# Reworked drain of the attention pipeline: last block summed in two query halves, with the tail of every engine unrolled and the final stores split

A Trainium2 kernel in raw Bass, reviewed for correctness before it was run.

## The reference

~~~python
import numpy as np
import jax
import jax.numpy as jnp
def _softmax(x, axis=-1):
    return jax.nn.softmax(x, axis=axis)
def _gelu(x):
    return jax.nn.gelu(x, approximate=True)
def _silu(x):
    return jax.nn.silu(x)
def _sigmoid(x):
    return jax.nn.sigmoid(x)
def _layernorm(x, axis=-1, eps=1e-05):
    m = jnp.mean(x, axis=axis, keepdims=True)
    v = jnp.var(x, axis=axis, keepdims=True)
    return (x - m) / jnp.sqrt(v + eps)
def _scatter_add(tgt, idx, src, axis=0):
    return tgt.at[idx].add(src)
def _segment_sum(src, seg, n):
    return jax.ops.segment_sum(src, seg, n)
kernel_name = 'mk_prb_d1_jaxref_r8_0d6f52'
def setup_inputs(seed: int=0):
    np.random.seed(seed)
    _w = jnp.asarray
    def _L0_attn_setup():
        import jax, jax.numpy as jnp
        import numpy as np
        DIM_IN, DIM_K, DIM_V, N_QUERY = (128, 128, 128, 8)
        def _kaiming_uniform(key, shape):
            fan_in = shape[-2] if len(shape) > 1 else shape[-1]
            gain = 1.0 / np.sqrt(3.0)
            bound = gain * np.sqrt(3.0 / fan_in)
            return jax.random.uniform(key, shape, jnp.float32, -bound, bound)
        key = jax.random.key(seed)
        kx, kq, kk, kv, ko = jax.random.split(key, 5)
        x = jax.random.normal(kx, (4, 256, DIM_IN), dtype=jnp.float32)
        proj_q = _kaiming_uniform(kq, (N_QUERY, DIM_IN, DIM_K))
        proj_k = _kaiming_uniform(kk, (DIM_IN, DIM_K))
        proj_v = _kaiming_uniform(kv, (DIM_IN, DIM_V))
        proj_o = _kaiming_uniform(ko, (N_QUERY, DIM_IN, DIM_V))
        return {'x': x, 'proj_q': proj_q, 'proj_k': proj_k, 'proj_v': proj_v, 'proj_o': proj_o}
    _L0_attn_in = _L0_attn_setup()
    def _L0_ffn_setup():
        import jax, jax.numpy as jnp
        import numpy as np
        A, M, H = (4, 128, 128)
        E, N = (8, 512)
        key = jax.random.key(seed)
        kx, k1, k2 = jax.random.split(key, 3)
        x = jax.random.normal(kx, (A, M, H), dtype=jnp.float32)
        w1 = jax.random.normal(k1, (E, H, N), dtype=jnp.float32) * 0.02
        w2 = jax.random.normal(k2, (E, N, H), dtype=jnp.float32) * 0.02
        return {'x': x, 'w1': w1, 'w2': w2}
    _L0_ffn_in = _L0_ffn_setup()
    _d = {'L0_attn_x': _L0_attn_in['x'], 'L0_attn_proj_q': _L0_attn_in['proj_q'], 'L0_attn_proj_k': _L0_attn_in['proj_k'], 'L0_attn_proj_v': _L0_attn_in['proj_v'], 'L0_attn_proj_o': _L0_attn_in['proj_o'], 'L0_ffn_w1': _L0_ffn_in['w1'], 'L0_ffn_w2': _L0_ffn_in['w2']}
    _x0 = _d['L0_attn_x']
    _d['L0_attn_x'] = jax.random.normal(jax.random.fold_in(jax.random.key(seed), 1), (8, 1024, 128), dtype=_x0.dtype)
    del _x0
    return _d
def reference(L0_attn_x, L0_attn_proj_q, L0_attn_proj_k, L0_attn_proj_v, L0_attn_proj_o, L0_ffn_w1, L0_ffn_w2):
    def _L0_attn_ref(x, proj_q, proj_k, proj_v, proj_o):
        import jax, jax.numpy as jnp
        import numpy as np
        DIM_IN, DIM_K, DIM_V, N_QUERY = (128, 128, 128, 8)
        def _kaiming_uniform(key, shape):
            fan_in = shape[-2] if len(shape) > 1 else shape[-1]
            gain = 1.0 / np.sqrt(3.0)
            bound = gain * np.sqrt(3.0 / fan_in)
            return jax.random.uniform(key, shape, jnp.float32, -bound, bound)
        Q = jnp.einsum('bnd,hdk->bhnk', x, proj_q)
        K = jnp.einsum('bmd,dk->bmk', x, proj_k)
        V = jnp.einsum('bmd,dv->bmv', x, proj_v)
        logits = jnp.einsum('bhnk,bmk->bhnm', Q, K)
        weights = jax.nn.softmax(logits, axis=-1)
        O = jnp.einsum('bhnm,bmv->bhnv', weights, V)
        Y = jnp.einsum('bhnv,hdv->bnd', O, proj_o)
        return Y
    def _L0_ffn_ref(x, w1, w2):
        import jax, jax.numpy as jnp
        import numpy as np
        A, M, H = (4, 128, 128)
        E, N = (8, 512)
        mid = jnp.einsum('amh,ehn->aemn', x, w1)
        out = jnp.einsum('aemn,enh->amh', mid, w2)
        return out
    x = L0_attn_x
    xn = _layernorm(x, axis=-1)
    x = x + _L0_attn_ref(xn, L0_attn_proj_q, L0_attn_proj_k, L0_attn_proj_v, L0_attn_proj_o) + _L0_ffn_ref(xn, L0_ffn_w1, L0_ffn_w2)
    return x
_drawn_inputs = setup_inputs
def setup_inputs(seed=0):
    import zlib
    import numpy as np
    out = dict(_drawn_inputs(seed))
    spreads = {}
    factors = {}
    for name, (base, spread) in spreads.items():
        noise = np.random.default_rng([zlib.crc32(name.encode()), seed]).standard_normal(out[name].shape)
        drawn = base * np.exp(spread * noise) if base else spread * noise
        out[name] = jnp.asarray(drawn.astype(out[name].dtype))
    for name, factor in factors.items():
        out[name] = (out[name] * factor).astype(out[name].dtype)
    return out
~~~

## The kernel before

This version passed the check below.

Parts that the change does not touch are left out, as marked.

~~~python
import math
import concourse.bass as bass
from concourse import mybir
from contextlib import ExitStack
F32, F16, U32 = mybir.dt.float32, mybir.dt.float16, mybir.dt.uint32
ALU = mybir.AluOpType
ACT = mybir.ActivationFunctionType
AX_X, AX_XY = mybir.AxisListType.X, mybir.AxisListType.XY
P = 128
EPS = 1e-5
TINY = 2.0 ** -100
EXPONENT = 0x7F800000
LOG_BOOST = math.log(16.0)
def attention_ffn(nc, x, wq, wk, wv, wo, w1, w2, out):
    B, N, D = x.shape
    H = wq.shape[0]
    E, _, M = w1.shape
    assert D == P and N == 1024 and H == 8 and M == 512
    NT = N // P
    HT = NT // 2
    TILES = B * NT
    PAIRS = B * H
    BLOCKS = 2 * PAIRS
    UNITS = 4 * BLOCKS
    PERIODS = UNITS + 9
    MC = M // P
    YW = P + 2
    BANK = 512
    SB = 6
    PR = 4
    RING = 12
    KEEP = 3 * NT
    AHEAD = NT + 2
    FIRST_TILES = ((0, HT), (HT, HT), (NT, AHEAD - NT))
# ... lines 35 to 37 left out
    with ctx:
        def sb(name, shape, dt):
            return ctx.enter_context(nc.sbuf_tensor(name, shape, dt))
        def pb(name, shape, dt=F32):
            return ctx.enter_context(nc.psum_tensor(name, shape, dt))
        def sem(name):
            return ctx.enter_context(nc.semaphore(name))
# ... lines 45 to 72 left out
        g_lo = sb("g_lo", [P, 2, BANK], F16)
        key_max = sb("key_max", [P, 2, P], F16)
        minus_max = sb("minus_max", [P, 2, P], F16)
        pr32 = sb("pr32", [P, PR, N], F32)
        pr_hi = sb("pr_hi", [P, RING, N], F16)
        pr_lo = sb("pr_lo", [P, RING, N], F16)
        t_hi = sb("t_hi", [P, BANK], F16)
        t_lo = sb("t_lo", [P, BANK], F16)
        recip = sb("recip", [P, 2, 2], F32)
        y_tmp = sb("y_tmp", [P, 2, 2, D], F32)
        ffn_tmp = sb("ffn_tmp", [P, D], F32)
        w1_sb = sb("w1_sb", [P, E, M], F32)
        w2_sb = sb("w2_sb", [P, E, MC, D], F32)
        w1T = sb("w1T", [P, E, M], F32)
        wkv = sb("wkv", [P, 2, P], F32)
        wkvT = sb("wkvT", [P, 2 * P], F32)
        wq_first = sb("wq_first", [P, H], F32)
        boost = sb("boost", [P, 1], F32)
        wq_sb = pr32[:, 0, :].rearrange("p (h k) -> p h k", h=H)
# ... lines 92 to 107 left out
            sem(n) for n in ("ln_stats", "ln_mean", "ln_var", "ln_rstd", "ln_xn32", "ln_hi", "xn_ready"))
        xT_ps, xT_ready = sem("xT_ps"), sem("xT_ready")
        g_ps, g_hi_ready, g_lo_ready = sem("g_ps"), sem("g_hi_ready"), sem("g_lo_ready")
        high_done, keys_max, turned, max_found, rowed, bias_ready = (
            sem(n) for n in ("high_done", "keys_max", "turned", "max_found", "rowed", "bias_ready"))
        scores_ready, exp_done, p_hi_ready, p_lo_ready = (
            sem(n) for n in ("scores_ready", "exp_done", "p_hi_ready", "p_lo_ready"))
        pv_done, t_hi_ready, t_lo_ready = sem("pv_done"), sem("t_hi_ready"), sem("t_lo_ready")
        y_ps, y_recip, y_scaled, y_added = sem("y_ps"), sem("y_recip"), sem("y_scaled"), sem("y_added")
        ffn_ps, ffn_scaled, ffn_added = sem("ffn_ps"), sem("ffn_scaled"), sem("ffn_added")
        w1_turned, w1_evacuated, f_ps, f_copied = (
            sem(n) for n in ("w1_turned", "w1_evacuated", "f_ps", "f_copied"))
        stored = sem("stored")
        block = ctx.enter_context(nc.Block())
        def x_hi(tile, count=1):
            return xT[:, 0, (tile % KEEP) * P:(tile % KEEP + count) * P]
        def x_lo(tile, count=1):
            return xT[:, 1, (tile % KEEP) * P:(tile % KEEP + count) * P]
        def batch_tile(k):
            return (k // (2 * H)) * NT
        def query_tile(k):
            return batch_tile(k) + (k % 2) * HT
        def head(k):
            return (k // 2) % H
        def bank(u, half):
            at = (2 * u + half) % SB
            return s_ps[:, at * BANK:(at + 1) * BANK]
# ... lines 135 to 137 left out
        a_ps = s_ps[:, 4 * BANK:6 * BANK]
        def c_ps(half):
            return s_ps[:, (2 + half) * BANK:(3 + half) * BANK]
        def first_turned(first):
            return (t_ps[:, BANK:2 * BANK] if first == 0 else s_ps[:, 3 * BANK:4 * BANK]).bitcast(F16)
        def summing(n):
            return (n + 1) // 4 - 2
        def sum_bank(k):
            return t_ps[:, (k % 2) * BANK:(k % 2 + 1) * BANK]
        W1_BANK, FOLD_BANK = 0, 1
        FOLDS = {4: 0, 5: 1}
# ... lines 149 to 166 left out
        def turn_tile(n):
            pair, at = divmod(n, 8)
            if n == 4:
                return NT
            return pair + NT if at == 0 and pair >= 1 and pair + NT < TILES else None
        def ln_slot(tile):
            return AHEAD + tile % 2
        def ln_tile(pair):
            return pair + AHEAD if 0 <= pair and pair + AHEAD < TILES else None
        def projected(k):
            return bank(4 * (k - 1) + 2, 1) if k >= 1 else sum_bank(0)
        def head_part(k, g):
            return bank(4 * k + 12 + g, 1)
        SPREAD = {5: 1, 9: 2}
        def amax_row(n):
            return bank(0, 0)[0:1, 0:P] if n is None else bank(n + 1, 0)[0:1, 0:P]
        def amax_spread_ps(n):
            return bank(0, 1)[:, 0:1] if n is None else bank(n + 2, 0)[:, 0:1]
        def ffn_part(n):
            return bank(n + 1, 0)[:, 0:D]
        F_CENTRED = 7
# ... lines 188 to 190 left out
        def _(sp):
            sp.dma_start(wkv[:, 0, :], wk).then_inc(kv_in, 16)
            sp.dma_start(wkv[:, 1, :], wv).then_inc(kv_in, 16)
            sp.dma_start(xacc[:, 0:HT, :], x_tiles[:, 0:HT, :]).then_inc(x_in[0], 16)
            sp.dma_start(xacc[:, HT:NT, :], x_tiles[:, HT:NT, :]).then_inc(x_in[1], 16)
            sp.dma_start(wo_sb, wo.rearrange("h d v -> d h v")).then_inc(o_in, 16)
            sp.dma_start(xacc[:, NT:AHEAD, :], x_tiles[:, NT:AHEAD, :]).then_inc(x_in[2], 16)
            sp.dma_start(w1_sb[:, :, :], w1.rearrange("e h n -> h e n")).then_inc(w1_in, 16)
            sp.dma_start(xacc[:, AHEAD:2 * NT, :], x_tiles[:, AHEAD:2 * NT, :]).then_inc(x_in[3], 16)
            sp.dma_start(w2_sb[:, :, :, :], w2.rearrange("e (c p) d -> p e c d", p=P)).then_inc(w2_in, 16)
            sp.dma_start(xacc[:, 2 * NT:TILES, :], x_tiles[:, 2 * NT:TILES, :]).then_inc(x_in[4], 16)
            for b in range(B):
                for half in range(2):
                    k = 2 * (b * H + H - 1) + half
                    first = query_tile(k)
                    sp.wait_ge(ffn_added, first + HT)
                    sp.wait_ge(y_added, 2 * k + 2)
                    sp.dma_start(out_tiles[:, first:first + HT, :], xacc[:, first:first + HT, :]).then_inc(stored, 16)
            sp.wait_ge(stored, 16 * 2 * B)
        @block.gpsimd
        def _(pool):
            pool.memset(ident[:, :], 0.0).then_inc(consts, 1)
            pool.memset(minus_half[:, :], -0.5).then_inc(consts, 1)
            pool.wait_ge(consts, 1)
            pool.affine_select(out=ident[:, :], in_=ident[:, :], compare_op=ALU.not_equal, fill=1.0,
                               base=0, pattern=[[-1, P]], channel_multiplier=1).then_inc(consts, 1)
            pool.wait_ge(consts, 3)
            pool.tensor_copy(centre[:, :], ident[:, :]).then_inc(consts, 1)
# ... lines 219 to 222 left out
            def first_rstd(g):
                first, count = FIRST_TILES[g]
                pool.wait_ge(ln_var, g + 1)
                pool.tensor_tensor(rstd[:, first:first + count], var_eps[:, first:first + count],
                                   minus_half[:, 0:count], ALU.pow).then_inc(ln_rstd, count)
            def xn_low(tile, row, tiles):
                pool.wait_ge(ln_hi, tile + tiles)
# ... lines 230 to 232 left out
                pool.tensor_tensor(xn_lo[:, at:at + tiles, 1:D], xn32[:, row:row + tiles, 1:D],
                                   xn_hi[:, at:at + tiles, 1:D], ALU.subtract).then_inc(xn_ready, tiles)
            first_rstd(0)
            first_rstd(1)
# ... lines 237 to 239 left out
            def normalise_next(tile):
# ... lines 241 to 244 left out
                pool.tensor_scalar(xn32[:, 0, 1:D], xacc[:, tile, 1:D], mean_var[:, slot, 0:1],
                                   rstd[:, slot:slot + 1], ALU.subtract, ALU.mult).then_inc(ln_xn32, 1)
            def p_low(u):
                pool.wait_ge(p_hi_ready, u + 1)
                pool.tensor_tensor(pr_lo[:, u % RING, :], pr32[:, u % PR, :], pr_hi[:, u % RING, :], ALU.subtract)\
                    .then_inc(p_lo_ready, 1)
            def add_head(k, g, ffn_adds):
                tile = query_tile(k) + 2 * g
                acc = xacc[:, tile:tile + 2, :]
                if ffn_adds >= 1:
                    pool.wait_ge(ffn_added, ffn_adds)
                if k >= 1 or g >= 1:
                    pool.wait_ge(y_added, 2 * k + g)
                pool.wait_ge(y_scaled, 2 * k + g + 1)
                pool.tensor_tensor(acc, acc, y_tmp[:, g, :, :], ALU.add).then_inc(y_added, 1)
            def add_ffn(tile, head_adds):
                acc = xacc[:, tile, :]
                pool.wait_ge(y_added, head_adds)
                pool.wait_ge(ffn_scaled, tile + 1)
                pool.tensor_tensor(acc, acc, ffn_tmp[:, :], ALU.add).then_inc(ffn_added, 1)
            head_adds = ffn_adds = 0
            for n in range(PERIODS + 1):
                k, at = divmod(n, 4)
                if n == 2:
                    xn_low(NT, NT, AHEAD - NT)
                if 1 <= n < UNITS:
                    p_low(n - 1)
                if at == 0 and 0 <= k - 3 < BLOCKS:
                    add_head(k - 3, 0, ffn_adds)
                    head_adds += 1
                if (tile := ffn_tile(n)) is not None:
# ... lines 276 to 281 left out
                    if n % 8 == 0:
                        slot = ln_slot(tile)
                        pool.wait_ge(ln_var, tile - AHEAD + len(FIRST_TILES) + 1)
                        pool.tensor_tensor(rstd[:, slot:slot + 1], var_eps[:, slot:slot + 1], minus_half[:, 0:1], ALU.pow)\
                            .then_inc(ln_rstd, 1)
                    if n % 8 == 1:
                        normalise_next(tile)
                    if n % 8 == 4:
                        xn_low(tile, 0, 1)
        @block.scalar
        def _(act):
            act.dma_start(wq_sb, wq.rearrange("h d k -> d h k")).then_inc(q_in, 16)
            act.wait_ge(consts, 3)
            act.activation(ident16[:, :], ident[:, :], ACT.Copy).then_inc(consts, 1)
            def split_high(tile, row, tiles):
                act.wait_ge(ln_xn32, tile + tiles)
                if tile > NT:
                    act.wait_ge(ln_hi, tile)
                at = tile % KEEP
                act.activation(xn_hi[:, at:at + tiles, 1:D], xn32[:, row:row + tiles, 1:D], ACT.Copy)\
                   .then_inc(ln_hi, tiles)
            def empty_w1(e):
                act.wait_ge(w1_turned, e + 1)
                act.activation(w1T[:, e, :], sum_bank(W1_BANK), ACT.Copy).then_inc(w1_evacuated, 1)
            def high_of_a(first, count):
                heads = a_ps.rearrange("p (h k) -> p h k", h=H)[:, first:first + count, :]
                act.activation(a_hi[:, first:first + count, :], heads, ACT.Copy, scale=inv_scale[:, 0:1])\
                   .then_inc(hi_ready, 1)
            def empty_c(half):
                act.wait_ge(folded, half + 2)
                act.activation(c32[:, half * BANK:(half + 1) * BANK], c_ps(half), ACT.Copy).then_inc(c_copied, 1)
            split_high(0, 0, HT)
            split_high(HT, HT, HT)
            act.wait_ge(transposed, 3)
            act.activation(woT, s_ps[:, N:2 * N], ACT.Copy).then_inc(evacuated, 1)
            act.wait_ge(scales, 1)
            high_of_a(0, 1)
            def g_high(k):
                act.wait_ge(g_ps, k + 1)
                act.activation(g_hi[:, k % 2, :], projected(k), ACT.Copy).then_inc(g_hi_ready, 1)
            def exponentials(u):
                act.wait_ge(scores_ready, u + 1)
                if u >= PR:
                    act.wait_ge(p_lo_ready, u - PR + 1)
                act.activation(pr32[:, u % PR, :], both_banks(u), ACT.Exp, bias=boost[:, 0:1], scale=scale[:, 0:1])\
                   .then_inc(exp_done, 1)
            def p_high(u):
                act.wait_ge(exp_done, u + 1)
                if u >= RING:
                    act.wait_ge(pv_done, (u - RING) // 4 + 1)
                act.activation(pr_hi[:, u % RING, :], pr32[:, u % PR, :], ACT.Copy).then_inc(p_hi_ready, 1)
            def t_high(k):
                act.wait_ge(pv_done, k + 1)
                if k >= 1:
                    act.wait_ge(y_ps, 2 * k)
                act.activation(t_hi[:, :], sum_bank(k), ACT.Copy).then_inc(t_hi_ready, 1)
            g_high(0)
            empty_c(0)
            high_of_a(1, H - 1)
            empty_c(1)
            for n in range(PERIODS):
                k, at = divmod(n, 4)
                if n < 4:
                    empty_w1(2 * n)
                if at == 1 and k + 1 < BLOCKS:
                    g_high(k + 1)
                if at == 2 and 0 <= k - 2 < BLOCKS:
                    t_high(k - 2)
                if 1 <= n <= UNITS:
                    exponentials(n - 1)
                if at == 2 and 2 <= n <= UNITS + 1:
                    p_high(n - 2)
                if at != 1 and 1 <= n <= UNITS:
                    p_high(n - 1)
                if n % 8 == 4 and (tile := ln_tile(n // 8 - 1)) is not None:
                    split_high(tile, 0, 1)
                if n == 7:
                    act.wait_ge(scales, 2)
                    act.activation(c_hi[:, :, 0:P], c32[:, :].rearrange("p (h k) -> p h k", h=H), ACT.Copy,
                                   scale=inv_scale[:, 1:2]).then_inc(hi_ready, 1)
        @block.tensor
        def _(pe):
            def three_pass(dst, lhs_hi, lhs_lo, rhs_hi, rhs_lo, start=True, stop=True):
                pe.matmul(dst, lhs_hi, rhs_hi, start=start, stop=False)
                pe.matmul(dst, lhs_hi, rhs_lo, start=False, stop=False)
                return pe.matmul(dst, lhs_lo, rhs_hi, start=False, stop=stop)
            def keep_going(count):
                for n in range(count):
                    pe.matmul(sum_bank(0).rearrange("p (n c) -> p n c", c=P), ident16[:, :],
                              ident16[:, :].unsqueeze(1).to_broadcast([P, 4, P]), start=True, stop=True)
# ... lines 372 to 374 left out
            for n in range(2):
                last = pe.matmul(t_ps[:, n * P:(n + 1) * P], wkv[:, n, :], centre[:, :], start=True, stop=True)
            last.then_inc(transposed, 1)
            pe.wait_ge(q_in, 16)
            for h in range(H):
                last = pe.transpose(s_ps[:, h * P:(h + 1) * P], wq_sb[:, h, :], ident[:, :])
            last.then_inc(transposed, 1)
            pe.wait_ge(kv_ready, 1)
            keep_going(5)
            pe.wait_ge(evacuated, 1)
            for h in range(H):
                last = pe.matmul(a_ps[:, h * P:(h + 1) * P], wqT[:, h, :], wkvT[:, 0:P], start=True, stop=True)
            last.then_inc(folded, 1)
            pe.wait_ge(o_in, 16)
            for h in range(H):
                last = pe.transpose(s_ps[:, N + h * P:N + (h + 1) * P], wo_sb[:, h, :], ident[:, :])
            last.then_inc(transposed, 1)
            def fold_c(half):
                pe.wait_ge(evacuated, 2)
                if half == 1:
                    pe.wait_ge(xT_ready, NT)
                pe.matmul(c_ps(half), wkvT[:, P:2 * P], woT[:, half * BANK:(half + 1) * BANK], start=True, stop=True)\
                  .then_inc(folded, 1)
            def turn_tiles(first):
                pe.wait_ge(xn_ready, first + HT)
                if first:
                    pe.wait_ge(evacuated, 2)
                for t in range(first, first + HT):
                    at = (t - first) * 2 * P
                    pe.transpose(first_turned(first)[:, at:at + P], xn_hi[:, t, :], ident16[:, :])
                    last = pe.transpose(first_turned(first)[:, at + P:at + 2 * P], xn_lo[:, t, :], ident16[:, :])
                last.then_inc(xT_ps, 1)
            def row_of_amax(weight, n):
                pe.wait_ge(amax_ready, weight + 1)
# ... lines 409 to 428 left out
            def high_pass(u, half):
# ... lines 430 to 464 left out
                if half == 1:
                    last.then_inc(high_done, 1)
            def low_passes(u):
                k, j = divmod(u, 4)
                pe.wait_ge(bias_ready, u + 1)
                if j == 0:
                    pe.wait_ge(g_lo_ready, k + 1)
                for t in range(NT):
# ... lines 473 to 475 left out
                    last = pe.matmul(dst, x_lo(batch_tile(k) + t), g_hi[:, k % 2, j * P:(j + 1) * P],
                                     start=False, stop=True, skip_group_check=True)
                last.then_inc(scores_ready, 1)
            def turn_keys_max(u):
                pe.wait_ge(keys_max, u + 1)
                if u >= 1:
                    pe.wait_ge(bias_ready, u)
                if u == 7:
                    pe.wait_ge(f_copied, 1)
# ... lines 485 to 487 left out
            def max_to_row(u):
# ... lines 489 to 491 left out
                if u % 4 == 2 and summing(u) >= 0:
                    pe.wait_ge(t_lo_ready, summing(u) + 1)
                pe.matmul(maxima_row(u), minus_max[:, u % 2, :], ident16[:, :], start=True, stop=True)\
                  .then_inc(rowed, 1)
            def weigh(k, t, first, rest):
# ... lines 497 to 500 left out
                if first:
                    if t == 0:
                        pe.wait_ge(p_lo_ready, 4 * k + 4)
                        if k >= 2:
                            pe.wait_ge(t_lo_ready, k - 1)
                        pe.wait_ge(bias_ready, min(4 * k + 6, UNITS))
                        if k == 1:
                            pe.wait_ge(f_copied, 1)
                    pe.matmul(dst, xn_hi[:, tile, :], p_hi, start=t == 0, stop=False)
                if rest:
                    pe.matmul(dst, xn_hi[:, tile, :], p_lo, start=False, stop=False)
                    done = pe.matmul(dst, xn_lo[:, tile, :], p_hi, start=False, stop=t == NT - 1)
                    if t == NT - 1:
                        done.then_inc(pv_done, 1)
            def fold_ffn(e):
                if e == 0:
                    pe.wait_ge(w2_in, 16)
                    pe.wait_ge(w1_evacuated, E)
                    pe.wait_ge(max_found, 4)
                    pe.wait_ge(bias_ready, 3)
                for c in range(MC):
                    last = pe.matmul(sum_bank(FOLD_BANK)[:, 0:D], w1T[:, e, c * P:(c + 1) * P], w2_sb[:, e, c, :],
                                     start=e == 0 and c == 0, stop=e == E - 1 and c == MC - 1)
                if e == E - 1:
                    last.then_inc(f_ps, 1)
            def chunk(n, place, first=True, rest=True):
                if n < 4 and rest:
                    turn_w1(2 * n + place)
                if n in FOLDS and rest:
                    for e in range(2):
                        fold_ffn(4 * FOLDS[n] + 2 * place + e)
                k, t = summing(n), 2 * ((n + 1) % 4) + 1 + place
                if t == NT:
                    k, t = k + 1, 0
                if 0 <= k < BLOCKS:
                    weigh(k, t, first, rest)
            def head_out(k, g):
                c_h, c_l = c_hi[:, head(k), :], c_lo[:, head(k), :]
                dst = head_part(k, g)
                for q in range(2):
                    cols = slice((2 * g + q) * P, (2 * g + q + 1) * P)
                    last = three_pass(dst[:, q * 256:q * 256 + YW], t_hi[:, cols], t_lo[:, cols], c_h, c_l)
                last.then_inc(y_ps, 1)
            def small_products(n):
                k, at = divmod(n, 4)
# ... lines 546 to 558 left out
                if at == 3 and 0 <= k - 2 < BLOCKS:
                    if k == 2:
                        pe.wait_ge(weights_ready, 3)
                    pe.wait_ge(t_lo_ready, k - 1)
                    if k >= 3:
                        pe.wait_ge(y_scaled, 2 * (k - 2))
                    head_out(k - 2, 0)
                if (tile := ffn_tile(n)) is not None:
                    pe.wait_ge(weights_ready, 4)
                    three_pass(ffn_part(n), x_hi(tile), x_lo(tile), f_hi[:, :], f_lo[:, :]).then_inc(ffn_ps, 1)
                if (tile := turn_tile(n)) is not None:
                    pe.wait_ge(xn_ready, tile + 1)
                    pe.transpose(turned_part(n)[:, 0:P], xn_hi[:, tile % KEEP, :], ident16[:, :])
                    pe.transpose(turned_part(n)[:, P:2 * P], xn_lo[:, tile % KEEP, :], ident16[:, :]).then_inc(xT_ps, 1)
                if at == 0 and 0 <= k - 3 < BLOCKS:
                    head_out(k - 3, 1)
            keep_going(8)
            row_of_amax(0, None)
            turn_tiles(0)
            spread_amax(0, None)
            keep_going(5)
            pe.wait_ge(weights_ready, 1)
            project(0)
            turn_tiles(HT)
            fold_c(0)
            for n in range(PERIODS):
                at = n % 4
                if n < UNITS:
                    high_pass(n, 0)
                if 1 <= n <= UNITS and at != 3:
                    max_to_row(n - 1)
                if n < UNITS:
                    high_pass(n, 1)
                if 1 <= n <= UNITS and at == 3:
                    max_to_row(n - 1)
                if n == 0:
                    fold_c(1)
                chunk(n, 0)
                small_products(n)
                if 1 <= n <= UNITS:
                    low_passes(n - 1)
                if at == 2:
                    chunk(n, 1, rest=False)
                if n < UNITS:
                    turn_keys_max(n)
                chunk(n, 1, first=at != 2)
        @block.vector
        def _(dve):
            dve.memset(xn_hi[:, :, 0:1], 1.0).then_inc(slot_set, 1)
            dve.memset(xn_lo[:, :, 0:1], 0.0).then_inc(slot_set, 1)
            dve.memset(boost[:, :], LOG_BOOST).then_inc(slot_set, 1)
            dve.memset(c_hi[:, :, P:YW], 0.0).then_inc(slot_set, 1)
            dve.memset(c_lo[:, :, P:YW], 0.0).then_inc(slot_set, 1)
            dve.memset(minus_max[:, :, :], 0.0).then_inc(slot_set, 1)
            dve.wait_ge(slot_set, 6)
            dve.memset(c_hi[0:1, :, P:P + 1], 1.0).then_inc(slot_set, 1)
            dve.memset(ones_row[:, :], 1.0).then_inc(slot_set, 1)
            dve.wait_ge(slot_set, 8)
            def tile_mean(slot):
                dve.bn_aggr(mean_var[:, slot, :], stats[:, slot, :]).then_inc(ln_mean, 1)
            def normalise(tile, slot, row):
                dve.tensor_scalar(xn32[:, row, 1:D], xacc[:, tile, 1:D], mean_var[:, slot, 0:1],
                                  rstd[:, slot:slot + 1], ALU.subtract, ALU.mult).then_inc(ln_xn32, 1)
            def split_high(tile, row, tiles):
                dve.wait_ge(ln_xn32, tile + tiles)
                dve.wait_ge(ln_hi, tile)
                at = tile % KEEP
                dve.tensor_copy(xn_hi[:, at:at + tiles, 1:D], xn32[:, row:row + tiles, 1:D]).then_inc(ln_hi, tiles)
            def find_amax(n, source):
                dve.tensor_reduce(amax[:, n:n + 1], source, AX_X, ALU.max, apply_absolute_value=True)\
# ... lines 629 to 632 left out
            def power_of_two(weight, n):
# ... lines 634 to 636 left out
                dve.tensor_scalar(scale[:, weight:weight + 1].bitcast(U32), amax_floor[:, weight:weight + 1].bitcast(U32),
                                  EXPONENT, None, ALU.bitwise_and).then_inc(scales_a, 1)
                dve.wait_ge(scales_a, 2 * weight + 2)
                dve.reciprocal(inv_scale[:, weight:weight + 1], scale[:, weight:weight + 1]).then_inc(scales, 1)
                dve.wait_ge(scales, weight + 1)
            def low_of_a(first, count):
                heads = a_ps.rearrange("p (h k) -> p h k", h=H)[:, first:first + count, :]
                dve.wait_ge(hi_ready, 1 if first == 0 else 2)
                dve.scalar_tensor_tensor(out=a_lo[:, first:first + count, :], in0=heads, scalar=inv_scale[:, 0:1],
                                         in1=a_hi[:, first:first + count, :], op0=ALU.mult, op1=ALU.subtract)\
# ... lines 647 to 654 left out
            def tile_means(g):
# ... lines 656 to 660 left out
                dve.tensor_scalar_add(var_eps[:, first:first + count], mean_var[:, first:first + count, 1], EPS)\
                   .then_inc(ln_var, 1)
            def normalise_first(g, begin=0, end=HT):
                first, count = FIRST_TILES[g]
                dve.wait_ge(ln_rstd, first + count)
                for t in range(first + begin, first + min(end, count)):
                    normalise(t, t, t)
            def copy_first(first):
                dve.wait_ge(xT_ps, first // HT + 1)
                dve.tensor_copy(xT[:, :, first * P:(first + HT) * P].rearrange("p k (t c) -> p k t c", c=P),
                                first_turned(first).rearrange("p (t k c) -> p k t c", k=2, c=P)).then_inc(xT_ready, HT)
            tile_stats(0)
            wq_turned = s_ps[:, 0:N].rearrange("p (h d) -> p h d", h=H)
# ... lines 674 to 693 left out
            def g_low(k):
                dve.wait_ge(g_hi_ready, k + 1)
                dve.tensor_tensor(g_lo[:, k % 2, :], projected(k), g_hi[:, k % 2, :], ALU.subtract).then_inc(g_lo_ready, 1)
            def max_of_keys(u):
                dve.wait_ge(high_done, u + 1)
# ... lines 699 to 701 left out
                dve.wait_ge(turned, u + 1)
                dve.tensor_reduce(minus_max[:, u % 2, 0:1], maxima_turned(u), AX_X, ALU.max, negate=True)\
                   .then_inc(max_found, 1)
            def place_bias(u):
                k, j = divmod(u, 4)
                dve.wait_ge(rowed, u + 1)
                if j == 0:
                    dve.wait_ge(g_lo_ready, k + 1)
                dve.tensor_copy(g_lo[0:1, k % 2, j * P:(j + 1) * P], maxima_row(u)[0:1, :]).then_inc(bias_ready, 1)
            def p_low_last():
                u = UNITS - 1
                dve.wait_ge(p_hi_ready, u + 1)
                dve.tensor_tensor(pr_lo[:, u % RING, :], pr32[:, u % PR, :], pr_hi[:, u % RING, :], ALU.subtract)\
                   .then_inc(p_lo_ready, 1)
            def t_low(k):
                dve.wait_ge(t_hi_ready, k + 1)
                dve.tensor_tensor(t_lo[:, :], sum_bank(k), t_hi[:, :], ALU.subtract).then_inc(t_lo_ready, 1)
            def scale_head(k, g):
                count = 2 * k + g + 1
                y = head_part(k, g).rearrange("p (q c) -> p q c", c=256)
                dve.wait_ge(y_ps, count)
                dve.reciprocal(recip[:, g, :], y[:, :, P]).then_inc(y_recip, 1)
                if count > 2:
                    dve.wait_ge(y_added, count - 2)
                dve.wait_ge(y_recip, count)
                dve.scalar_tensor_tensor(out=y_tmp[:, g, :, :], in0=y[:, :, 0:D], scalar=scale[:, 1:2],
                                         in1=recip[:, g, :].unsqueeze(2).to_broadcast([P, 2, D]),
                                         op0=ALU.mult, op1=ALU.mult).then_inc(y_scaled, 1)
            def scale_ffn(n, tile):
                dve.wait_ge(ffn_ps, tile + 1)
                if tile >= 1:
                    dve.wait_ge(ffn_added, tile)
                dve.tensor_scalar(ffn_tmp[:, :], ffn_part(n), scale[:, 2:3], None, ALU.mult).then_inc(ffn_scaled, 1)
            def copy_turned(n, tile):
                at = (tile % KEEP) * P
                dve.wait_ge(xT_ps, tile - NT + 3)
                dve.tensor_copy(xT[:, :, at:at + P], turned_part(n)[:, 0:2 * P].rearrange("p (k c) -> p k c", k=2))\
                   .then_inc(xT_ready, 1)
            def between_maxima(n):
# ... lines 741 to 759 left out
                if n == 6:
                    dve.wait_ge(f_ps, 1)
                    dve.tensor_copy(f32w[:, :], sum_bank(FOLD_BANK)[:, 0:D]).then_inc(f_copied, 1)
                if n == F_CENTRED:
                    dve.wait_ge(f_ps, 2)
                    dve.tensor_copy(f32w[:, :], ffn_part(n)).then_inc(f_copied, 1)
                if n == 10:
                    dve.tensor_scalar(f_hi[:, :], f32w[:, :], inv_scale[:, 2:3], None, ALU.mult).then_inc(hi_ready, 1)
            def before_bias(n):
                pair, at = divmod(n, 8)
                if at == 0 and (tile := ln_tile(pair)) is not None:
                    if pair == 0:
                        dve.wait_ge(x_in[3], 16)
                    if tile == 2 * NT:
                        dve.wait_ge(x_in[4], 16)
                    dve.bn_stats(stats[:, ln_slot(tile), :], xacc[:, tile, :]).then_inc(ln_stats, 1)
                if at == 1 and (tile := ln_tile(pair)) is not None:
                    dve.wait_ge(ln_stats, tile + 1)
                    dve.wait_ge(ln_xn32, tile - 1)
                    tile_mean(ln_slot(tile))
                if at == 3 and (tile := ln_tile(pair)) is not None:
                    dve.wait_ge(ln_mean, tile + 1)
                    slot = ln_slot(tile)
                    dve.tensor_scalar_add(var_eps[:, slot:slot + 1], mean_var[:, slot, 1:2], EPS).then_inc(ln_var, 1)
                if n < 4:
                    dve.wait_ge(w1_turned, 2 * n + 2)
                    dve.tensor_copy(w1T[:, 2 * n + 1, :], sum_bank(W1_BANK)).then_inc(w1_evacuated, 1)
                if n == 0:
                    normalise_first(2)
# ... lines 789 to 796 left out
                if n == 8:
                    dve.wait_ge(hi_ready, 3)
                    dve.scalar_tensor_tensor(out=c_lo[:, :, 0:P], in0=c32[:, :].rearrange("p (h k) -> p h k", h=H),
                                             scalar=inv_scale[:, 1:2], in1=c_hi[:, :, 0:P],
                                             op0=ALU.mult, op1=ALU.subtract).then_inc(weights_ready, 1)
                if n == 11:
                    dve.wait_ge(hi_ready, 4)
                    dve.scalar_tensor_tensor(out=f_lo[:, :], in0=f32w[:, :], scalar=inv_scale[:, 2:3], in1=f_hi[:, :],
                                             op0=ALU.mult, op1=ALU.subtract).then_inc(weights_ready, 1)
            g_low(0)
            for n in range(PERIODS):
                if 1 <= n <= UNITS:
                    place_bias(n - 1)
                if n < UNITS:
                    max_of_keys(n)
                between_maxima(n)
                if n < UNITS:
                    find_max(n)
                before_bias(n)
                if n == UNITS + 1:
                    p_low_last()
            last = query_tile(BLOCKS - 1) + 2
            dve.wait_ge(y_scaled, 2 * BLOCKS)
            dve.wait_ge(ffn_added, TILES)
            dve.wait_ge(y_added, 2 * BLOCKS - 4)
            dve.tensor_tensor(xacc[:, last:last + 2, :], xacc[:, last:last + 2, :], y_tmp[:, 1, :, :], ALU.add)\
               .then_inc(y_added, 1)
_INS = ['L0_attn_x', 'L0_attn_proj_q', 'L0_attn_proj_k', 'L0_attn_proj_v', 'L0_attn_proj_o', 'L0_ffn_w1', 'L0_ffn_w2']
def kernel(**inputs):
    import numpy as _np
    import concourse.bacc as _bacc
    from concourse import mybir as _mybir
    from concourse.bass_utils import run_bass_kernel_spmd as _run
    nc = _bacc.Bacc("TRN2", target_bir_lowering=False, num_devices=1)
    arrays, args = {}, []
    for name in _INS:
        a = _np.ascontiguousarray(inputs[name])
        arrays[f"in_{name}_dram"] = a
        args.append(nc.dram_tensor(f"in_{name}_dram", a.shape, _mybir.dt.from_np(a.dtype), kind="ExternalInput").ap())
    shape = inputs['L0_attn_x'].shape
    args.append(nc.dram_tensor("out_0_dram", shape, _mybir.dt.float32, kind="ExternalOutput").ap())
# ... lines 838 to 841 left out
~~~

## The change

The steady loops now stop once their regular work is done, and the last block gets a hand-scheduled drain. Its weighted sum is computed in two halves of 256 queries, one in each sum bank, so that evacuating and projecting the first half overlaps summing the second. The last low part is split by keys for the same reason. The final head contribution is scaled and added straight into `xacc` on the vector engine, and the last store is divided so that its first two tiles leave earlier.

~~~diff
--- before.py
+++ after.py
@@ -21,9 +21,9 @@
     TILES = B * NT
     PAIRS = B * H
     BLOCKS = 2 * PAIRS
     UNITS = 4 * BLOCKS
-    PERIODS = UNITS + 9
+    LAST = BLOCKS - 1
     MC = M // P
     YW = P + 2
     BANK = 512
     SB = 6
@@ -78,8 +78,9 @@
         pr_lo = sb("pr_lo", [P, RING, N], F16)
         t_hi = sb("t_hi", [P, BANK], F16)
         t_lo = sb("t_lo", [P, BANK], F16)
         recip = sb("recip", [P, 2, 2], F32)
+        recip_last = sb("recip_last", [P, 2], F32)
         y_tmp = sb("y_tmp", [P, 2, 2, D], F32)
         ffn_tmp = sb("ffn_tmp", [P, D], F32)
         w1_sb = sb("w1_sb", [P, E, M], F32)
         w2_sb = sb("w2_sb", [P, E, MC, D], F32)
@@ -113,8 +114,9 @@
         scores_ready, exp_done, p_hi_ready, p_lo_ready = (
             sem(n) for n in ("scores_ready", "exp_done", "p_hi_ready", "p_lo_ready"))
         pv_done, t_hi_ready, t_lo_ready = sem("pv_done"), sem("t_hi_ready"), sem("t_lo_ready")
         y_ps, y_recip, y_scaled, y_added = sem("y_ps"), sem("y_recip"), sem("y_scaled"), sem("y_added")
+        last_added = sem("last_added")
         ffn_ps, ffn_scaled, ffn_added = sem("ffn_ps"), sem("ffn_scaled"), sem("ffn_added")
         w1_turned, w1_evacuated, f_ps, f_copied = (
             sem(n) for n in ("w1_turned", "w1_evacuated", "f_ps", "f_copied"))
         stored = sem("stored")
@@ -172,8 +174,10 @@
         def ln_slot(tile):
             return AHEAD + tile % 2
         def ln_tile(pair):
             return pair + AHEAD if 0 <= pair and pair + AHEAD < TILES else None
+        def queries(both, half):
+            return both[:, half * 2 * P:(half + 1) * 2 * P]
         def projected(k):
             return bank(4 * (k - 1) + 2, 1) if k >= 1 else sum_bank(0)
         def head_part(k, g):
             return bank(4 * k + 12 + g, 1)
@@ -198,16 +202,24 @@
             sp.dma_start(w1_sb[:, :, :], w1.rearrange("e h n -> h e n")).then_inc(w1_in, 16)
             sp.dma_start(xacc[:, AHEAD:2 * NT, :], x_tiles[:, AHEAD:2 * NT, :]).then_inc(x_in[3], 16)
             sp.dma_start(w2_sb[:, :, :, :], w2.rearrange("e (c p) d -> p e c d", p=P)).then_inc(w2_in, 16)
             sp.dma_start(xacc[:, 2 * NT:TILES, :], x_tiles[:, 2 * NT:TILES, :]).then_inc(x_in[4], 16)
+            def store(b, half, first, count, sums):
+                k = 2 * (b * H + H - 1) + half
+                tile = query_tile(k) + first
+                sp.wait_ge(ffn_added, query_tile(k) + HT)
+                if 2 * k + sums < 2 * BLOCKS:
+                    sp.wait_ge(y_added, 2 * k + sums)
+                else:
+                    sp.wait_ge(last_added, 2)
+                sp.dma_start(out_tiles[:, tile:tile + count, :], xacc[:, tile:tile + count, :]).then_inc(stored, 16)
             for b in range(B):
-                for half in range(2):
-                    k = 2 * (b * H + H - 1) + half
-                    first = query_tile(k)
-                    sp.wait_ge(ffn_added, first + HT)
-                    sp.wait_ge(y_added, 2 * k + 2)
-                    sp.dma_start(out_tiles[:, first:first + HT, :], xacc[:, first:first + HT, :]).then_inc(stored, 16)
-            sp.wait_ge(stored, 16 * 2 * B)
+                store(b, 0, 0, HT, 2)
+                if b < B - 1:
+                    store(b, 1, 0, HT, 2)
+            store(B - 1, 1, 0, 2, 1)
+            store(B - 1, 1, 2, 2, 2)
+            sp.wait_ge(stored, 16 * (2 * B + 1))
         @block.gpsimd
         def _(pool):
             pool.memset(ident[:, :], 0.0).then_inc(consts, 1)
             pool.memset(minus_half[:, :], -0.5).then_inc(consts, 1)
@@ -262,9 +274,9 @@
                 pool.wait_ge(y_added, head_adds)
                 pool.wait_ge(ffn_scaled, tile + 1)
                 pool.tensor_tensor(acc, acc, ffn_tmp[:, :], ALU.add).then_inc(ffn_added, 1)
             head_adds = ffn_adds = 0
-            for n in range(PERIODS + 1):
+            for n in range(UNITS + 2):
                 k, at = divmod(n, 4)
                 if n == 2:
                     xn_low(NT, NT, AHEAD - NT)
                 if 1 <= n < UNITS:
@@ -287,8 +299,11 @@
                     if n % 8 == 1:
                         normalise_next(tile)
                     if n % 8 == 4:
                         xn_low(tile, 0, 1)
+            add_head(LAST - 1, 0, TILES)
+            add_head(LAST - 1, 1, TILES)
+            add_head(LAST, 0, TILES)
         @block.scalar
         def _(act):
             act.dma_start(wq_sb, wq.rearrange("h d k -> d h k")).then_inc(q_in, 16)
             act.wait_ge(consts, 3)
@@ -334,13 +349,17 @@
                 act.wait_ge(pv_done, k + 1)
                 if k >= 1:
                     act.wait_ge(y_ps, 2 * k)
                 act.activation(t_hi[:, :], sum_bank(k), ACT.Copy).then_inc(t_hi_ready, 1)
+            def t_high_last(half):
+                act.wait_ge(pv_done, LAST + 1 + half)
+                act.wait_ge(y_ps, 2 * LAST - 1 + half)
+                act.activation(queries(t_hi, half), queries(sum_bank(LAST + half), half), ACT.Copy).then_inc(t_hi_ready, 1)
             g_high(0)
             empty_c(0)
             high_of_a(1, H - 1)
             empty_c(1)
-            for n in range(PERIODS):
+            for n in range(UNITS + 3):
                 k, at = divmod(n, 4)
                 if n < 4:
                     empty_w1(2 * n)
                 if at == 1 and k + 1 < BLOCKS:
@@ -358,8 +377,10 @@
                 if n == 7:
                     act.wait_ge(scales, 2)
                     act.activation(c_hi[:, :, 0:P], c32[:, :].rearrange("p (h k) -> p h k", h=H), ACT.Copy,
                                    scale=inv_scale[:, 1:2]).then_inc(hi_ready, 1)
+            for half in range(2):
+                t_high_last(half)
         @block.tensor
         def _(pe):
             def three_pass(dst, lhs_hi, lhs_lo, rhs_hi, rhs_lo, start=True, stop=True):
                 pe.matmul(dst, lhs_hi, rhs_hi, start=start, stop=False)
@@ -511,8 +532,25 @@
                     pe.matmul(dst, xn_hi[:, tile, :], p_lo, start=False, stop=False)
                     done = pe.matmul(dst, xn_lo[:, tile, :], p_hi, start=False, stop=t == NT - 1)
                     if t == NT - 1:
                         done.then_inc(pv_done, 1)
+            def weigh_last(slot):
+                half = slot // 4
+                units = slice((4 * LAST) % RING + 2 * half, (4 * LAST) % RING + 2 * half + 2)
+                dst = queries(sum_bank(LAST + half), half).rearrange("p (j c) -> p j c", j=2)
+                if slot % 4 == 0:
+                    pe.wait_ge(t_lo_ready, LAST - 1 + half)
+                if slot == 0:
+                    pe.wait_ge(bias_ready, UNITS)
+                for t in (2 * (slot % 4), 2 * (slot % 4) + 1):
+                    tile = (batch_tile(LAST) + t) % KEEP
+                    p_hi, p_lo = pr_hi[:, units, t * P:(t + 1) * P], pr_lo[:, units, t * P:(t + 1) * P]
+                    pe.wait_ge(p_lo_ready, UNITS - 2 if half == 0 else UNITS + t // HT)
+                    pe.matmul(dst, xn_hi[:, tile, :], p_hi, start=t == 0, stop=False)
+                    pe.matmul(dst, xn_hi[:, tile, :], p_lo, start=False, stop=False)
+                    done = pe.matmul(dst, xn_lo[:, tile, :], p_hi, start=False, stop=t == NT - 1)
+                    if t == NT - 1:
+                        done.then_inc(pv_done, 1)
             def fold_ffn(e):
                 if e == 0:
                     pe.wait_ge(w2_in, 16)
                     pe.wait_ge(w1_evacuated, E)
@@ -531,9 +569,9 @@
                         fold_ffn(4 * FOLDS[n] + 2 * place + e)
                 k, t = summing(n), 2 * ((n + 1) % 4) + 1 + place
                 if t == NT:
                     k, t = k + 1, 0
-                if 0 <= k < BLOCKS:
+                if 0 <= k < LAST:
                     weigh(k, t, first, rest)
             def head_out(k, g):
                 c_h, c_l = c_hi[:, head(k), :], c_lo[:, head(k), :]
                 dst = head_part(k, g)
@@ -580,9 +618,9 @@
             pe.wait_ge(weights_ready, 1)
             project(0)
             turn_tiles(HT)
             fold_c(0)
-            for n in range(PERIODS):
+            for n in range(UNITS + 3):
                 at = n % 4
                 if n < UNITS:
                     high_pass(n, 0)
                 if 1 <= n <= UNITS and at != 3:
@@ -601,8 +639,23 @@
                     chunk(n, 1, rest=False)
                 if n < UNITS:
                     turn_keys_max(n)
                 chunk(n, 1, first=at != 2)
+            for slot in range(8):
+                weigh_last(slot)
+                if slot == 2:
+                    pe.wait_ge(t_lo_ready, LAST)
+                    head_out(LAST - 1, 0)
+                if slot == 3:
+                    pe.wait_ge(y_scaled, 2 * (LAST - 1))
+                    head_out(LAST - 1, 1)
+                if slot == 6:
+                    pe.wait_ge(t_lo_ready, LAST + 1)
+                    pe.wait_ge(y_scaled, 2 * LAST - 1)
+                    head_out(LAST, 0)
+            pe.wait_ge(t_lo_ready, LAST + 2)
+            pe.wait_ge(y_scaled, 2 * LAST)
+            head_out(LAST, 1)
         @block.vector
         def _(dve):
             dve.memset(xn_hi[:, :, 0:1], 1.0).then_inc(slot_set, 1)
             dve.memset(xn_lo[:, :, 0:1], 0.0).then_inc(slot_set, 1)
@@ -707,13 +760,19 @@
                 dve.wait_ge(rowed, u + 1)
                 if j == 0:
                     dve.wait_ge(g_lo_ready, k + 1)
                 dve.tensor_copy(g_lo[0:1, k % 2, j * P:(j + 1) * P], maxima_row(u)[0:1, :]).then_inc(bias_ready, 1)
-            def p_low_last():
+            def p_low_last(half):
                 u = UNITS - 1
+                keys = slice(half * HT * P, (half + 1) * HT * P)
                 dve.wait_ge(p_hi_ready, u + 1)
-                dve.tensor_tensor(pr_lo[:, u % RING, :], pr32[:, u % PR, :], pr_hi[:, u % RING, :], ALU.subtract)\
+                dve.wait_ge(p_lo_ready, u + half)
+                dve.tensor_tensor(pr_lo[:, u % RING, keys], pr32[:, u % PR, keys], pr_hi[:, u % RING, keys], ALU.subtract)\
                    .then_inc(p_lo_ready, 1)
+            def t_low_last(half):
+                dve.wait_ge(t_hi_ready, LAST + 1 + half)
+                dve.tensor_tensor(queries(t_lo, half), queries(sum_bank(LAST + half), half), queries(t_hi, half), ALU.subtract)\
+                   .then_inc(t_lo_ready, 1)
             def t_low(k):
                 dve.wait_ge(t_hi_ready, k + 1)
                 dve.tensor_tensor(t_lo[:, :], sum_bank(k), t_hi[:, :], ALU.subtract).then_inc(t_lo_ready, 1)
             def scale_head(k, g):
@@ -803,25 +862,38 @@
                     dve.wait_ge(hi_ready, 4)
                     dve.scalar_tensor_tensor(out=f_lo[:, :], in0=f32w[:, :], scalar=inv_scale[:, 2:3], in1=f_hi[:, :],
                                              op0=ALU.mult, op1=ALU.subtract).then_inc(weights_ready, 1)
             g_low(0)
-            for n in range(PERIODS):
+            for n in range(UNITS + 1):
                 if 1 <= n <= UNITS:
                     place_bias(n - 1)
                 if n < UNITS:
                     max_of_keys(n)
                 between_maxima(n)
                 if n < UNITS:
                     find_max(n)
                 before_bias(n)
-                if n == UNITS + 1:
-                    p_low_last()
-            last = query_tile(BLOCKS - 1) + 2
-            dve.wait_ge(y_scaled, 2 * BLOCKS)
+            p_low_last(0)
+            t_low(LAST - 1)
+            p_low_last(1)
+            scale_head(LAST - 1, 0)
+            scale_head(LAST - 1, 1)
+            t_low_last(0)
+            scale_head(LAST, 0)
+            t_low_last(1)
+            first = query_tile(LAST) + 2
+            y = head_part(LAST, 1).rearrange("p (q c) -> p q c", c=256)
+            dve.wait_ge(y_ps, 2 * BLOCKS)
+            dve.reciprocal(recip[:, 1, :], y[:, :, P]).then_inc(y_recip, 1)
+            dve.wait_ge(y_recip, 2 * BLOCKS)
+            dve.tensor_scalar(recip_last[:, :], recip[:, 1, :], scale[:, 1:2], None, ALU.mult).then_inc(y_recip, 1)
+            dve.wait_ge(y_recip, 2 * BLOCKS + 1)
             dve.wait_ge(ffn_added, TILES)
             dve.wait_ge(y_added, 2 * BLOCKS - 4)
-            dve.tensor_tensor(xacc[:, last:last + 2, :], xacc[:, last:last + 2, :], y_tmp[:, 1, :, :], ALU.add)\
-               .then_inc(y_added, 1)
+            for q in range(2):
+                acc = xacc[:, first + q, :]
+                dve.scalar_tensor_tensor(out=acc, in0=y[:, q, 0:D], scalar=recip_last[:, q:q + 1], in1=acc,
+                                         op0=ALU.mult, op1=ALU.add).then_inc(last_added, 1)
 _INS = ['L0_attn_x', 'L0_attn_proj_q', 'L0_attn_proj_k', 'L0_attn_proj_v', 'L0_attn_proj_o', 'L0_ffn_w1', 'L0_ffn_w2']
 def kernel(**inputs):
     import numpy as _np
     import concourse.bacc as _bacc
~~~

## The check

The check is the build for the chip, then a run in the instruction-level simulator with its race detector on. The run must end, and the outputs must be finite and agree with the reference within bounds. The ways it can end:

A. it passes
B. a data race: two accesses to the same memory (SBUF, PSUM or DRAM) that nothing orders, a PSUM bank conflict among them
C. a semaphore race: a wait that different increments can meet, or an increment or clear that is not ordered with a wait and can change what the wait sees
D. deadlock or hang: instructions wait on each other for ever, whether the build finds the cycle, the simulator stops, or the run times out
E. NaN or inf turns up in an output or on the way
F. wrong values: finite, but they differ from the reference by more than the check allows
G. a read of memory that was never written or still holds another tile's data, or an access out of bounds
H. the build refuses the kernel: no space, an operand or instruction that the hardware rules do not allow, or a check of the builder such as low-precision accumulation
I. the chip stops the program with an error

## The review, before the run

Constants: UNITS=512, BLOCKS=128, LAST=127, RING=12, SB=6.

**Loop cuts.**
- PE and ACT run to n=514. `summing` places block 126 at n=510..514, and `k < LAST` drops only block 127. `t_high(126)` falls at n=514.
- `head_out(125, 0/1)` falls at n=511/512, so 126 and 127 are left to the tail.
- DVE stops at 512. `max_to_row` forces `t_low(j)` into period 4j+10, and score-bank reuse forces `scale_head(j, 0/1)` into 4j+11 and 4j+12. Block 125 is therefore inside the loop and 126 outside.
- Pool stops at 513, after `add_head(125, 1)` if that falls at 4j+13, as the old `PERIODS + 1` bound suggests.
- `ffn_tile` is hidden. Its last tile must fall by n=512, or `add_head(LAST - 1, 0, TILES)` waits for ever. Passing TILES suggests it does.

**Counts.**
- `pv_done`: 127, then 128 and 129. `t_high_last` waits 128+half.
- `t_lo_ready`: 127, 128, 129, as PE expects.
- `p_lo_ready`: Pool gives 511. The DVE halves wait 511 and 512 before reaching 512 and 513, so no other increment can satisfy those waits. PE waits 510, then 512 for t<4 and 513 after. These match units 508–509 and the two key halves of unit 511.
- `y_scaled` ends at 255, and nobody waits for 256. `y_recip` reaches 257. `y_added` ends at 255, and `last_added` supplies the final two.
- Stores: 8+7+2=17, matching `16 * (2 * B + 1)`.

**Sum banks.**
- Half 0 uses t_ps bank 1. It waits for `t_low(125)` (126) and `bias_ready` 512, which covers the maxima rows.
- Half 1 uses bank 0. It waits `t_lo_ready` 127, when block 126 has been evacuated.
- Each half opens with `start=t == 0` in its own bank, and ACT/DVE read the other bank meanwhile.
- Ring slots 4..5 and 6..7 do not wrap. Columns 0:256 and 256:512 match `head_out`'s `cols`.

**t_hi and t_lo.** Half 0 is overwritten after `y_ps` 253 and half 1 after 254, exactly when `head_out(126, g)` has finished reading. `t_low(126)` is covered through PE's wait on 127.

**Head banks, the doubtful place.** (2u+1)%6 gives:

| head_part | bank |
|---|---|
| (125,0) | 5 |
| (125,1) | 1 |
| (126,0) | 1 |
| (126,1) | 3 |
| (127,0) | 3 |
| (127,1) | 5 |

`head_out(126, 0)` overwrites what `scale_head(125, 1)` reads, which needs `y_scaled` 252. PE waits only `t_lo_ready` 127 there. `head_out(127, 0)` needs 254 but waits 253, plus `t_lo_ready` 128.

In DVE program order `t_low(126)` follows `scale_head(125, 1)`, and `t_low_last(0)` follows `scale_head(126, 1)`. An in-order DVE therefore closes both gaps. The Trainium skill's "PSUM — Partial Sum Buffer" page calls the VectorE queue strict FIFO and ties semaphore updates to instruction completion.

`head_out(126, 1)` overwrites bank 3, the scores of unit 511. `p_low_last(0)` waits `p_hi_ready` 512 before `t_low(126)` issues, so that exponential is finished.

**Scratch.** Reuse of `recip` is ordered by DVE's waits on its own semaphores. `y_tmp` is guarded by `y_added` count-2.

**xacc.** The final DVE add touches tiles 62 and 63. It waits `y_added` 252 (`add_head(125, 1)`) and `ffn_added` 64. Pool's remaining adds touch 56..61. The split stores wait 255 for 60–61 and `last_added` 2 for 62–63.

**Deadlock.** The chain closes without a cycle: t_low(126) → head_out(126,0/1) → scale_head(126) → t_low_last(0) → head_out(127,0) → scale_head(127,0) → t_low_last(1) → head_out(127,1). From DVE, Pool's `add_head(126, 0)` needs only `y_scaled` 253, so DVE's wait for `y_added` 253 is met.

**Operands and numerics.** The fused add has one PSUM input, with fp32 scalar and `in1` in SBUF. Folding `scale` into `recip_last` changes only rounding. `recip_last` costs eight bytes per partition.

Least trust: the `y_scaled` waits before `head_out(LAST - 1, 0)` and `head_out(LAST, 0)`, which hold only through DVE order.

Chances: A 80%, B 7%, C 2%, D 6%, E 1%, F 1%, G 1%, H 2%, I 0%.

Forecast: A.

## The result

The version passed the check. It also gave the right result on a Trainium2 chip.

## An earlier try

An earlier version of this change failed with a semaphore race:

~~~text
SemaphoreRace: DVE (I-36431) increments semaphore 154:y_added from 255 to 256 and is not ordered after SP (I-109)'s wait for it >= 255, which can be met by Pool (I-2855) (incremented it to 255) and also by this update: on hardware the wait may pass after either.
~~~

From that version to this one:

~~~diff
--- before.py
+++ after.py
@@ -73,18 +73,19 @@
         g_lo = sb("g_lo", [P, 2, BANK], F16)
         key_max = sb("key_max", [P, 2, P], F16)
         minus_max = sb("minus_max", [P, 2, P], F16)
         pr32 = sb("pr32", [P, PR, N], F32)
         pr_hi = sb("pr_hi", [P, RING, N], F16)
         pr_lo = sb("pr_lo", [P, RING, N], F16)
         t_hi = sb("t_hi", [P, BANK], F16)
         t_lo = sb("t_lo", [P, BANK], F16)
         recip = sb("recip", [P, 2, 2], F32)
+        recip_last = sb("recip_last", [P, 2], F32)
         y_tmp = sb("y_tmp", [P, 2, 2, D], F32)
         ffn_tmp = sb("ffn_tmp", [P, D], F32)
         w1_sb = sb("w1_sb", [P, E, M], F32)
         w2_sb = sb("w2_sb", [P, E, MC, D], F32)
         w1T = sb("w1T", [P, E, M], F32)
         wkv = sb("wkv", [P, 2, P], F32)
         wkvT = sb("wkvT", [P, 2 * P], F32)
         wq_first = sb("wq_first", [P, H], F32)
         boost = sb("boost", [P, 1], F32)
@@ -108,18 +109,19 @@
             sem(n) for n in ("ln_stats", "ln_mean", "ln_var", "ln_rstd", "ln_xn32", "ln_hi", "xn_ready"))
         xT_ps, xT_ready = sem("xT_ps"), sem("xT_ready")
         g_ps, g_hi_ready, g_lo_ready = sem("g_ps"), sem("g_hi_ready"), sem("g_lo_ready")
         high_done, keys_max, turned, max_found, rowed, bias_ready = (
             sem(n) for n in ("high_done", "keys_max", "turned", "max_found", "rowed", "bias_ready"))
         scores_ready, exp_done, p_hi_ready, p_lo_ready = (
             sem(n) for n in ("scores_ready", "exp_done", "p_hi_ready", "p_lo_ready"))
         pv_done, t_hi_ready, t_lo_ready = sem("pv_done"), sem("t_hi_ready"), sem("t_lo_ready")
         y_ps, y_recip, y_scaled, y_added = sem("y_ps"), sem("y_recip"), sem("y_scaled"), sem("y_added")
+        last_added = sem("last_added")
         ffn_ps, ffn_scaled, ffn_added = sem("ffn_ps"), sem("ffn_scaled"), sem("ffn_added")
         w1_turned, w1_evacuated, f_ps, f_copied = (
             sem(n) for n in ("w1_turned", "w1_evacuated", "f_ps", "f_copied"))
         stored = sem("stored")
         block = ctx.enter_context(nc.Block())
         def x_hi(tile, count=1):
             return xT[:, 0, (tile % KEEP) * P:(tile % KEEP + count) * P]
         def x_lo(tile, count=1):
             return xT[:, 1, (tile % KEEP) * P:(tile % KEEP + count) * P]
@@ -199,19 +201,22 @@
             sp.dma_start(xacc[:, NT:AHEAD, :], x_tiles[:, NT:AHEAD, :]).then_inc(x_in[2], 16)
             sp.dma_start(w1_sb[:, :, :], w1.rearrange("e h n -> h e n")).then_inc(w1_in, 16)
             sp.dma_start(xacc[:, AHEAD:2 * NT, :], x_tiles[:, AHEAD:2 * NT, :]).then_inc(x_in[3], 16)
             sp.dma_start(w2_sb[:, :, :, :], w2.rearrange("e (c p) d -> p e c d", p=P)).then_inc(w2_in, 16)
             sp.dma_start(xacc[:, 2 * NT:TILES, :], x_tiles[:, 2 * NT:TILES, :]).then_inc(x_in[4], 16)
             def store(b, half, first, count, sums):
                 k = 2 * (b * H + H - 1) + half
                 tile = query_tile(k) + first
                 sp.wait_ge(ffn_added, query_tile(k) + HT)
-                sp.wait_ge(y_added, 2 * k + sums)
+                if 2 * k + sums < 2 * BLOCKS:
+                    sp.wait_ge(y_added, 2 * k + sums)
+                else:
+                    sp.wait_ge(last_added, 2)
                 sp.dma_start(out_tiles[:, tile:tile + count, :], xacc[:, tile:tile + count, :]).then_inc(stored, 16)
             for b in range(B):
                 store(b, 0, 0, HT, 2)
                 if b < B - 1:
                     store(b, 1, 0, HT, 2)
             store(B - 1, 1, 0, 2, 1)
             store(B - 1, 1, 2, 2, 2)
             sp.wait_ge(stored, 16 * (2 * B + 1))
         @block.gpsimd
@@ -869,25 +874,31 @@
                 before_bias(n)
             p_low_last(0)
             t_low(LAST - 1)
             p_low_last(1)
             scale_head(LAST - 1, 0)
             scale_head(LAST - 1, 1)
             t_low_last(0)
             scale_head(LAST, 0)
             t_low_last(1)
-            scale_head(LAST, 1)
-            last = query_tile(BLOCKS - 1) + 2
-            dve.wait_ge(y_scaled, 2 * BLOCKS)
+            first = query_tile(LAST) + 2
+            y = head_part(LAST, 1).rearrange("p (q c) -> p q c", c=256)
+            dve.wait_ge(y_ps, 2 * BLOCKS)
+            dve.reciprocal(recip[:, 1, :], y[:, :, P]).then_inc(y_recip, 1)
+            dve.wait_ge(y_recip, 2 * BLOCKS)
+            dve.tensor_scalar(recip_last[:, :], recip[:, 1, :], scale[:, 1:2], None, ALU.mult).then_inc(y_recip, 1)
+            dve.wait_ge(y_recip, 2 * BLOCKS + 1)
             dve.wait_ge(ffn_added, TILES)
             dve.wait_ge(y_added, 2 * BLOCKS - 4)
-            dve.tensor_tensor(xacc[:, last:last + 2, :], xacc[:, last:last + 2, :], y_tmp[:, 1, :, :], ALU.add)\
-               .then_inc(y_added, 1)
+            for q in range(2):
+                acc = xacc[:, first + q, :]
+                dve.scalar_tensor_tensor(out=acc, in0=y[:, q, 0:D], scalar=recip_last[:, q:q + 1], in1=acc,
+                                         op0=ALU.mult, op1=ALU.add).then_inc(last_added, 1)
 _INS = ['L0_attn_x', 'L0_attn_proj_q', 'L0_attn_proj_k', 'L0_attn_proj_v', 'L0_attn_proj_o', 'L0_ffn_w1', 'L0_ffn_w2']
 def kernel(**inputs):
     import numpy as _np
     import concourse.bacc as _bacc
     from concourse import mybir as _mybir
     from concourse.bass_utils import run_bass_kernel_spmd as _run
     nc = _bacc.Bacc("TRN2", target_bir_lowering=False, num_devices=1)
     arrays, args = {}, []
     for name in _INS:
~~~

## Why

The earlier try decides the riskiest place, the count on `y_added`. There the last DVE add ended in `.then_inc(y_added, 1)`, and the split store waited for 255, an intermediate value. `scale_head(LAST, 1)` had made DVE wait for 254, but nothing ordered DVE's add against Pool's `add_head(LAST, 0, TILES)`. Either could take the count from 254 to 255. The tool says so: "on hardware the wait may pass after either." Had DVE's add come first, tiles 60 and 61 could have been stored without their last head sum.

The kernel before the change waited for 256, the full total, so the order of the last two increments did not matter. Splitting the store made it matter.

Now DVE's two adds increment `last_added`, and the last store takes `sp.wait_ge(last_added, 2)`. In the printed code only Pool increments `y_added`. It ends at 255, in Pool's order: 253 and 254 for block 126, 255 for `add_head(127, 0)`. The store of tiles 56..59 waits 254 and that of 60..61 waits 255. Tiles 62..63 get their last Pool add from `add_head(125, 1)`, count 252, which DVE waits for. The stores are 8+7+2=17, as `16 * (2 * B + 1)` says.

`p_lo_ready` has the same shape: Pool raises it to 511, DVE adds two, and PE waits for 512 in between. The line `dve.wait_ge(p_lo_ready, u + half)` makes DVE start only at 511. Without it both DVE halves could make 512 while Pool's unit 510 was still pending. Not run.

**Sum banks.** Half 0 goes to bank 1 and half 1 to bank 0 through `sum_bank(LAST + half)`. PE waits `t_lo_ready` 126 and 127, by which the old sums in each bank are evacuated, and `bias_ready` 512 before slot 0. With both halves in one bank, PE could write half 1 while ACT and DVE read half 0: a bank conflict unless more waits were added. Not run.

**Head banks.** `head_part` gives banks 5 and 1 for block 125, 1 and 3 for 126, 3 and 5 for 127. `head_out(126, 0)` reuses the bank that `scale_head(125, 1)` reads. PE waits only for `t_lo_ready` 127, which `t_low(126)` raises after the loop. The place of `scale_head(125, 1)` is in left-out lines, so the order rests on its falling inside the loop. `head_out(127, 0)` reuses bank 3; `t_low_last(0)` stands after `scale_head(LAST - 1, 1)` in DVE's code, so `t_lo_ready` 128 covers it. Moving `t_low_last(0)` up past that call would leave only the wait for 253, one short. Not run.

**t_hi.** Each half is overwritten after `y_ps` 253 and 254, when `head_out(126, 0)` and `head_out(126, 1)` have read it. `t_low_last` follows through `t_hi_ready`.

**Same-engine reads.** `recip` and `recip_last` are each read behind a wait on `y_recip`, 256 and 257. The Trainium skill's "VectorE: DVE Perf Modes" reports that a per-partition scalar read by the next op without such a wait came back stale on trn2.

The evidence does not settle which single waits are needed, since no run leaves one out. The repair of the earlier try also brought in `recip_last` and the fused add. The error names only `y_added`, so the fused add is not shown to be part of the cure.

## On a chip

This version gave the right result on a Trainium2 chip, so nothing is left open for that run. The message of the earlier try speaks of what "on hardware" may happen, and one right chip run would not by itself show that such an order is safe. For the orders that rest on DVE's sequence alone, the ground is the code and the skill's statement that the VectorE queue is strict FIFO.

## The review in hindsight

The forecast of A was right. Two steps carried it: the count that `y_added` "ends at 255, and `last_added` supplies the final two", and the check on `p_lo_ready` that "no other increment can satisfy those waits". The table of head banks, with the two bank reuses that are covered through DVE's order, was also right and was placed honestly as the point of least trust. The closing line there speaks of a `y_scaled` wait before `head_out(LAST - 1, 0)`; the tail has none at that place, as the review itself says under the table.

One step was left implicit. For `y_added` the review gave the totals and the split from `last_added`, both right, but did not say in words which engine raises each value. That question is what separates this version from the earlier try, where a second engine could have supplied 255. The review spelled the test out for `p_lo_ready`; it applies here too.

## What to carry to other kernels

When a wait for a semaphore's full total is split into waits for smaller values, list every engine that increments it. For each intermediate value, check which increments could bring the count to it, and what keeps every increment that the waiter does not mean from coming first. DMAs issued in order need not complete in order. A separate semaphore for the second engine, as `last_added` here, takes its increments out of that count; the order of the memory accesses still has to be checked.

Where a PSUM bank is reused behind a wait that seems one short, look for another wait whose producer is a compute instruction that stands after the bank's last read in the reading engine's code.
